# A change to a kernel

A Trainium2 kernel in raw Bass. Each change is traced through the code before it is run; then its result is given, and at the end why.

## The inputs

From the reference program:

~~~python
kernel_name = 'mk_seq_postln_d1_jaxref_r8_310f0e'
~~~

The reference program's inputs, by name, type and shape:

~~~text
L0_attn_x: float32 [16, 512, 128]
L0_attn_Wq: float32 [128, 128]
L0_attn_Wk: float32 [128, 128]
L0_attn_Wv: float32 [128, 128]
L0_attn_Wo: float32 [128, 128]
L0_attn_G1: float32 [128, 8]
L0_attn_G2: float32 [8, 128]
L0_attn_gamma: float32 [128]
L0_attn_beta: float32 [128]
L0_attn_theta: float32 [16, 1, 8]
L0_ffn_router_w: float32 [8, 128]
L0_ffn_rg: float32 [8, 128, 512]
L0_ffn_ru: float32 [8, 128, 512]
L0_ffn_rd: float32 [8, 512, 128]
L0_ffn_sg: float32 [128, 1024]
L0_ffn_su: float32 [128, 1024]
L0_ffn_sd: float32 [1024, 128]
~~~

## The kernel

This version passes the check below. Parts that the changes do not touch are left out, as marked.

~~~python
import concourse.bass as bass
from concourse import mybir
from contextlib import ExitStack
f32 = mybir.dt.float32
f32r = mybir.dt.float32r
bf16 = mybir.dt.bfloat16
i32 = mybir.dt.int32
u32 = mybir.dt.uint32
ALU = mybir.AluOpType
ACT = mybir.ActivationFunctionType
AX = mybir.AxisListType
P = 128
D = 128
B, S = 16, 512
NC = S // P
T = 64
NS = S // T - 1
# ... lines 18 to 29 left out
GROUPS = [(0, 4), (4, 4), (8, 2)]
EPS = 1e-5
EPS_RMS = 2.0 ** -23
FAR = 16384.0
TWO_PI = [6.28125, 0.0019350051879882812, 3.01991598e-07]
MAGIC = 12582912.0
PI_IN = 3.1415925
def build(nc, x, wqk, wvg, g1t, g2, wo, gamma, beta, theta, rwt, rg, ru, rd, sg, su, sd, out):
    x_v = x.rearrange("b (c p) d -> b p c d", p=P)
    out_v = out.rearrange("b (c p) d -> b p c d", p=P)
    ctx = ExitStack()
    with ctx:
        def sb(name, shape, dt=f32):
            return ctx.enter_context(nc.sbuf_tensor(name, shape, dt))
        def sem(name):
            return ctx.enter_context(nc.semaphore(name))
        xg_d = nc.dram_tensor("dispatched_rows", [SLOTS, RW], f32, kind="Internal").ap()
        sum_d = nc.dram_tensor("summed_rows", [NT, D], f32, kind="Internal").ap()
        sum_b = sum_d.rearrange("(b p c) d -> b p (c d)", b=B, p=P)
        x1_d = nc.dram_tensor("x1_rows", [LATE, P, NC * D], f32, kind="Internal").ap()
        ident = sb("ident", [P, P])
# ... lines 51 to 57 stand in the diff
        eoff = sb("eoff", [P, NC, 8])
        minus_half = sb("minus_half", [P, 8])
        gam = sb("gam", [P, D])
        bet = sb("bet", [P, D])
        empty = sb("empty", [P, CT * RW])
        zeros = sb("zeros", [P, D])
        theta_s = sb("theta_s", [P, 2])
        phase = sb("phase", [P, 1])
        COARSE, FINE = S // 32, 32
        PARTS = 2 * (COARSE + FINE)
        table = sb("table", [P, 2, S])
        rwt_s = sb("rwt_s", [P, E])
        wo_s = sb("wo_s", [P, D])
        xgT_hi = sb("xgT_hi", [P, 2, CAP], f32r)
        xgT_lo = sb("xgT_lo", [P, 2, CAP], f32r)
        we_hi = sb("we_hi", [P, 2, 2, FR], f32r)
        we_lo = sb("we_lo", [P, 2, 2, FR], f32r)
        wqk_hi, wqk_lo = we_hi[:, 1, 0], we_lo[:, 1, 0]
        wvg_hi, wvg_lo = we_hi[:, 1, 1, 0:2 * D], we_lo[:, 1, 1, 0:2 * D]
        warm = sb("warm", [P, 1])
        xin = sb("xin", [P, 2, NC, D])
# ... lines 79 to 82 left out
        QT = sb("QT", [P, 2, 2, 2, 2 * P])
# ... lines 84 to 86 left out
        Kt = sb("Kt", [P, 2, NC, 256])
        VP = sb("VP", [P, 2, NC, 512])
        EM = sb("EM", [P, 2, 2, 8, T])
        SM = sb("SM", [P, NS, 128])
        steps = SM[:].rearrange("p k n -> p (k n)")
# ... lines 92 to 139 left out
        wraw = flat(QT).rearrange("p (e g n) -> p e g n", e=2, g=2)
# ... lines 141 to 148 left out
        x1t = sb("x1t", [P, 2, NC, D])
        expert = sb("expert", [P, 1])
        second = sb("second", [P, CT])
        share = sb("share", [P, 2, CT])
        goal_i = sb("goal_i", [P, 2, CT], i32)
        mv3 = sb("mv3", [P, NB, NC, 2])
        minus_mean = sb("minus_mean", [P, NB, NC])
        rs3 = sb("rs3", [P, NB, NC])
        shift = sb("shift", [P, NB, NC])
        EB2 = ctx.enter_context(nc.psum_tensor("energy_banks", [P, 2, 512], f32))
        EG2 = ctx.enter_context(nc.psum_tensor("energy_and_gate_banks", [P, 2, 512], f32))
        banks = [ctx.enter_context(nc.psum_tensor(f"bank{i}", [P, 512], f32)) for i in range(4)]
        PB, OB, SBK, GB, UB = banks[0:2], EG2[:, 0], banks[2], EG2[:, 1], banks[3]
        AV2 = EB2[:, :, 4 * T:8 * T]
        EB = [EB2[:, 0], EB2[:, 1], GB, UB]
        ld_w = sem("weights_loaded"); ld_q = sem("wqk_loaded"); ld_g = sem("wv_g1_g2_loaded"); ld_t = sem("theta_loaded"); z_vp = sem("values_cleared"); z_qm = sem("q_by_head_cleared"); ld_x = sem("x_loaded"); c_pool = sem("pool_constants"); c_id = sem("identity")
        c_dve = sem("dve_constants"); c_sin = sem("table_ready"); c_g = sem("g1g2_product"); a_wq = sem("wqk_hi_ready"); v_wq = sem("wqk_lo_ready"); v_ang = sem("angles_ready"); a_g = sem("g1g2_copied"); a_wvg = sem("wvg_hi_ready"); v_wvg = sem("wvg_lo_ready"); a_bf = sem("before_ready"); c_warm = sem("act_table_warm")
        pe_xT = sem("x_transposed")
        pe_qk = sem("qk_projected")
        pe_vg = sem("vg_projected")
        pe_kt = sem("k_by_token")
        pe_E = sem("energies")
        pe_S = sem("state_summed")
        pe_av = sem("attention_out")
        pe_wo = sem("wo_projected")
        pe_x1T = sem("x1_transposed")
        pe_lg = sem("logits")
        pe_gt = sem("shared_gate")
        pe_up = sem("shared_up")
        pe_dn = sem("shared_down")
        a_hh = sem("hidden_hi"); v_hl = sem("hidden_lo"); a_dT = sem("down_copied"); pe_dT = sem("down_turned_back")
        a_x1h = sem("x1hi_ready"); v_x1l = sem("x1lo_ready"); a_sf = sem("shared_silu"); v_h = sem("shared_hidden"); v_xs = sem("shared_added")
        pe_pos = sem("positions")
        a_xhi = sem("xhi_ready"); a_silu = sem("silu_ready"); a_v = sem("v_ready"); a_th = sem("gate_ready")
        a_kt = sem("kt_ready"); a_out = sem("out_copied"); a_x1T = sem("x1T_ready"); a_tw = sem("route_tanh")
        v_xlo = sem("xlo_ready"); v_qk = sem("qk_turned"); v_mask = sem("energies_masked"); v_S = sem("state_masked")
        v_y = sem("gated"); v_bn = sem("stats"); v_ag = sem("moments"); v_ve = sem("variance_eps"); v_ln = sem("ln_steps")
        v_x1 = sem("x1_ready"); v_lg = sem("logits_copied"); v_rt = sem("route_steps"); v_M = sem("choices_ready")
        v_gap = sem("gap_ready"); v_slot = sem("slots_ready"); v_pos = sem("positions_read")
        v_e0 = sem("first_expert_noted"); v_tok = sem("tokens_noted")
        v_M2 = sem("mean_square_steps"); v_P = sem("slot_steps")
        g_xb = sem("x_beta"); g_r1 = sem("rstd1"); g_r2 = sem("rstd2")
        g_fill = sem("dispatch_table_filled"); g_sc = (sem("rows_dispatched_even"), sem("rows_dispatched_odd"))
        g_q0 = (sem("first_q_by_head_first"), sem("first_q_by_head_second")); g_qm = (sem("q_by_head_first"), sem("q_by_head_second"))
        sp_x1 = sem("sums_stored"); xs_free = sem("sums_kept")
        e_ld = sem("expert_weights_loaded"); e_ldx = sem("expert_rows_loaded"); e_xT = sem("e_transposed"); e_gt = sem("e_gate"); e_gu = sem("e_up"); e_dn = sem("e_down")
        e_hi = sem("e_xhi"); e_lo = sem("e_xlo"); e_silu = sem("e_silu"); e_h = sem("e_hidden"); e_y = sem("e_copied")
        e_w = sem("e_weights_split"); s_ld = sem("shared_loaded"); sd_ld = sem("shared_down_loaded_again"); s_w = sem("shared_split")
# ... lines 197 to 203 left out
        def need(eng, s, value):
            if value > 0:
                eng.wait_ge(s, value)
# ... lines 207 to 223 left out
        def q_by_head(eng, par, g2, h, loaded):
            rows = slice(16 * h, 16 * h + 16)
            eng.dma_start(QM[rows, g2, :, :, h % 2].rearrange("p t c n -> p (t c) n"),
                          QT[rows, par, g2].rearrange("p t (c n) -> p (t c) n", c=2)).then_inc(loaded, 16)
# ... lines 228 to 249 left out
        def position_bank(b):
            if no_ffn(b):
                return (UB[:] if b < B - 1 else PB[1])[:, 0:8 * NC]
            return SBK[:, P:P + 8 * NC]
# ... lines 254 to 273 left out
        def _(sp):
# ... lines 275 to 287 left out
            sp.wait_ge(c_pool, 1)
# ... lines 289 to 382 left out
        def _(gp):
# ... lines 384 to 386 left out
            g.affine_select(out=ident[:], in_=ident[:], compare_op=ALU.not_equal, fill=1.0, base=0,
                            pattern=[[-1, P]], channel_multiplier=1).then_inc(c_id, 1)
            g.memset(zeros[:], 0.0).then_inc(c_pool, 1)
            g.iota(pos_n, [[1, FINE]], base=0, channel_multiplier=0,
                   allow_small_or_imprecise_dtypes=True).then_inc(c_pool, 1)
            g.memset(bits[:], 1.0).then_inc(c_pool, 1)
            gp.wait_ge(c_pool, 3)
            g.affine_select(out=bits[:], in_=bits[:], compare_op=ALU.is_ge, fill=0.0, base=0,
                            pattern=[[-16, 8]], channel_multiplier=1).then_inc(c_pool, 1)
            gp.wait_ge(c_pool, 4)
            g.affine_select(out=bits[:], in_=bits[:], compare_op=ALU.is_ge, fill=0.0, base=7,
                            pattern=[[16, 8]], channel_multiplier=-1).then_inc(c_pool, 1)
            g.memset(causal[:], 1.0).then_inc(c_pool, 1)
            g.memset(before_f, 1.0).then_inc(c_pool, 1)
            g.memset(ones[:], 1.0).then_inc(c_pool, 1)
            g.memset(headmask[:], 1.0).then_inc(c_pool, 1)
            g.memset(minus_half[:], -0.5).then_inc(c_pool, 1)
            g.memset(seen[:], 0.0).then_inc(c_pool, 1)
            g.iota(iota8[:], [[0, 2 * NC], [1, 8]], base=0, channel_multiplier=0,
                   allow_small_or_imprecise_dtypes=True).then_inc(c_pool, 1)
            g.iota(eoff[:], [[0, NC], [CAP, 8]], base=0, channel_multiplier=0,
                   allow_small_or_imprecise_dtypes=True).then_inc(c_pool, 1)
            for n, rows in ((13, slice(0, T)), (14, slice(T, P))):
                gp.wait_ge(c_pool, n)
                g.affine_select(out=causal[rows], in_=causal[rows], compare_op=ALU.is_ge, fill=0.0, base=0,
                                pattern=[[1, T]], channel_multiplier=-1).then_inc(c_pool, 1)
# ... lines 413 to 424 stand in the diff
                   allow_small_or_imprecise_dtypes=True).then_inc(c_pool, 1)
            g.memset(expert[:], 0.0).then_inc(c_pool, 1)
            gp.wait_ge(ld_q, 16)
# ... lines 428 to 434 stand in the diff
            gp.wait_ge(z_qm, 1)
            gp.wait_ge(v_qk, 2)
            for g2 in (0, 1):
                for h in range(4, 8):
                    q_by_head(gp, 0, g2, h, g_q0[g2])
            xg_r = xg_d.rearrange("(e p j) d -> e p (j d)", e=E, p=P)
            gp.wait_ge(ld_w, 4 * 16)
            def step(b, par):
                f = b + 1
                def first_rstd(n):
                    need(gp, v_ve, 2 * n - 1)
                    g.tensor_tensor(rs[:], ve[:], minus_half[:, 0:NC], ALU.pow).then_inc(g_r1, 1)
                def split_shared(i):
                    hi, lo = (ws_hi[:, i], ws_lo[:, i]) if i < 2 else (flat(sd_hi), flat(sd_lo))
                    g.tensor_copy(hi, sraw[i]).then_inc(s_w, 1)
                    gp.wait_ge(s_w, 2 * i + 1)
                    g.tensor_tensor(lo, sraw[i], hi.bitcast(f32), ALU.subtract).then_inc(s_w, 1)
                def input_and_bias(n):
                    need(gp, ld_x, 16 * (n + 1))
                    need(gp, v_ln, 8 * (n - 1))
                    g.tensor_tensor(xb[:, n % 2], xin[:, n % 2], bet[:].unsqueeze(1).broadcast_to([P, NC, D]),
                                    ALU.add).then_inc(g_xb, 1)
                def dispatch(n, js):
                    need(gp, g_fill, P)
                    need(gp, v_slot, n - 1)
                    need(gp, v_e0, n - 1)
                    need(gp, v_tok, n - 1)
                    need(gp, a_tw, n - 1)
                    for j in js:
                        if n == B - 1 and j == 4:
                            first_rstd(B)
                        g.indirect_dma_start(out=xg_d, out_offset=bass.IndirectOffsetOnAxis(ap=slot[:, n % 2, j:j + 1], axis=0),
# ... lines 467 to 473 stand in the diff
                    if b == 1:
                        split_shared(2)
                if 3 <= b < DIRECT + 2:
                    need(gp, pe_av, 4 * b + 1)
                    dispatch(b - 1, (0,))
                    need(gp, pe_S, NS * b + 4)
                    dispatch(b - 1, (1, 2, 3))
                    first_rstd(b)
                    need(gp, pe_S, NS * b + 6)
                    dispatch(b - 1, (4, 5, 6, 7))
                elif b == DIRECT + 2:
                    need(gp, pe_av, 4 * b + 1)
                    dispatch(b - 1, (0,))
                    need(gp, pe_S, NS * b + 4)
                    dispatch(b - 1, (1,))
                    first_rstd(b)
                    need(gp, pe_av, 4 * b + 2)
                    dispatch(b - 1, (2, 3, 4))
                    need(gp, pe_S, NS * b + 6)
                    dispatch(b - 1, (5,))
# ... lines 494 to 497 left out
                elif DIRECT + 2 < b < B - 1:
                    need(gp, pe_av, 4 * b)
                    dispatch(b - 1, (0,))
                    need(gp, pe_S, NS * b + 2)
# ... lines 502 to 505 left out
                    need(gp, pe_S, NS * b + 4)
# ... lines 507 to 510 left out
                    need(gp, pe_S, NS * b + 6)
# ... lines 512 to 516 left out
                elif b == B - 1:
                    need(gp, pe_av, 4 * b)
                    dispatch(b - 1, (0,))
                    need(gp, pe_S, NS * b + 2)
# ... lines 521 to 523 left out
                    need(gp, pe_S, NS * b + 4)
# ... lines 525 to 528 left out
                    need(gp, pe_S, NS * b + 6)
                    dispatch(b - 1, (7,))
                elif b > 0 and b < 3:
# ... lines 532 to 559 left out
            def step(e, par):
# ... lines 561 to 564 left out
                for n, (t0, cnt) in enumerate(GROUPS):
                    need(gp, e_y, 3 * e + n + 1)
                    for t in range(t0, t0 + cnt):
                        g.indirect_dma_start(out=sum_d, out_offset=bass.IndirectOffsetOnAxis(ap=goal_i[:, par, t:t + 1], axis=0),
# ... lines 569 to 581 left out
        def _(act):
            a = nc.scalar
            act.wait_ge(c_pool, 1)
# ... lines 585 to 596 left out
            def copy_out(b, c, par):
                need(act, pe_av, 4 * b + c + 1)
                need(act, pe_wo, b - 1)
                a.activation(oT[:, par, P * c:P * (c + 1)].rearrange("p (s n) -> p s n", s=2), AV2[:, :, T * c:T * (c + 1)],
                             ACT.Copy).then_inc(a_out, 1)
# ... lines 602 to 630 left out
            def step(b, par):
                f, fp = b + 1, 1 - par
                front, core = within(b, -1, 14), within(b, 0, B - 1)
# ... lines 634 to 643 left out
                def keys_by_token():
                    for i in (0, 1):
                        need(act, pe_kt, 2 * f + i + 1)
                        need(act, pe_S, NS * (f - 1))
                        a.activation(Kt[:, fp, 2 * i:2 * i + 2], PB[i][:].rearrange("p (c n) -> p c n", c=2),
# ... lines 649 to 659 left out
                    for i in range(4):
                        silu(f, fp, i)
                    act.wait_ge(z_vp, 1)
                    values(f, fp, 0)
                    values(f, fp, 1)
                    input_hi(1)
                    keys_by_token()
                def first_blocks():
                    if b > 0:
                        input_hi()
                    else:
                        clear(VP[:, 1].rearrange("p c n -> p (c n)"), 4 * 512).then_inc(z_vp, 1)
                    if b > 0:
                        copy_out(b - 1, 3, 1 - par)
                    silu(f, fp, 0)
                    if b == 0:
                        silu(f, fp, 1)
                    copy_out(b, 0, par)
                    if b > 0:
                        silu(f, fp, 1)
                    silu(f, fp, 2)
# ... lines 681 to 687 stand in the diff
                    values(f, fp, 1)
                    copy_out(b, 2, par)
                    keys_by_token()
                def with_feed_forward():
                    if b == 2:
                        input_hi()
                    copy_out(b - 1, 3, 1 - par)
                    if b > 2:
                        input_hi()
                        rows_turned()
                        rows_hi()
                        if shared_turn(b - 1) is not None:
                            copy_down(shared_turn(b - 1))
                        silu(f, fp, 0)
                    else:
                        silu(f, fp, 0)
                        rows_turned()
                        rows_hi()
                    copy_out(b, 0, par)
                    if b == 2:
                        silu(f, fp, 1)
# ... lines 709 to 787 left out
                elif b < 2:
                    first_blocks()
                elif b < DIRECT + 2:
                    with_feed_forward()
                elif b < B - 1:
# ... lines 793 to 798 left out
            def vp_view(par, c):
                v = VP[:, par, c]
                return bass.AP(tensor=v.tensor, offset=v.offset, ap=[list(v.ap[0]), [128, 4], [40, 4], [1, 8]])
# ... lines 802 to 897 left out
        def _(dve):
# ... lines 899 to 901 left out
            def link(ins):
                n_c[0] += 1
                ins.then_inc(c_dve, 1)
                dve.wait_ge(c_dve, n_c[0])
            dve.wait_ge(c_pool, 5)
# ... lines 907 to 934 left out
            def turn(f, fp, i):
                dst = QT[:, fp, :, i] if i < 2 else KT[:, fp, i % 2]
                need(dve, a_silu, 4 * f + i + 1)
                need(dve, pe_av, 4 * (f - 1))
                if i < 2:
                    need(dve, g_qm[1], loads_of_q(f - 2))
                    if f == 2:
                        need(dve, g_q0[1], P // 2)
                activated, angles = sq[:, i % 2], table[:, i % 2]
                if i < 2:
                    activated, angles = (z.rearrange("p (g n) -> p g n", g=2) for z in (activated, angles))
                v.tensor_tensor(dst, activated, angles, ALU.mult).then_inc(v_qk, 1)
            def mask(b, par, c):
                if within(b, 0, B - 1):
                    need(dve, pe_av, 4 * b + c - 1)
                    for i in (0, 1):
                        need(dve, pe_E, 8 * b + 2 * c + i + 1)
                        v.tensor_tensor(EM[:, c % 2, i].rearrange("p (r h) n -> p r h n", r=2),
                                        (EG2, EB2)[i][:, :, 0:4 * T].rearrange("p r (h n) -> p r h n", h=4),
                                        causal[:].unsqueeze(1).unsqueeze(1).broadcast_to([P, 2, 4, T]), ALU.mult).then_inc(v_mask, 1)
            def mask_state(b, k):
# ... lines 956 to 962 stand in the diff
                    need(dve, pe_dT, q + 1)
                else:
                    need(dve, pe_dn, q + 1)
                need(dve, xs_free, q + 1)
                if q == 0:
                    need(dve, g_fill, P)
                v.tensor_tensor(xs[:, q % 2], rows, bank[:].rearrange("p (c d) -> p c d", c=NC), ALU.add).then_inc(v_xs, 1)
            def shared_hidden(b, f, q=None):
                q = shared_turn(b) if q is None else q
                if q is not None:
                    n = 8 * q + f
                    need(dve, a_sf, n + 1)
                    need(dve, pe_up, n + 1)
                    v.tensor_tensor(sf[:, n % SF], sf[:, n % SF], UB[:], ALU.mult).then_inc(v_h, 1)
            def hidden_lo(b, f, q=None):
                q = shared_turn(b) if q is None else q
                if q is not None:
                    n = 8 * q + f
                    need(dve, a_hh, n + 1)
                    v.tensor_tensor(hs_lo[f], sf[:, n % SF], hs_hi[:, f].bitcast(f32), ALU.subtract).then_inc(v_hl, 1)
# ... lines 983 to 1050 left out
            def read_positions(b):
                need(dve, pe_pos, b - 1)
                posb = position_bank(b).rearrange("p (c e) -> p c e", c=NC)
                v.tensor_scalar(over[:], posb, float(CAP), FAR, ALU.is_ge, ALU.mult).then_inc(v_P, 1)
# ... lines 1055 to 1070 left out
            def step(b, par):
                f, fp = b + 1, 1 - par
                front = within(b, -1, 14)
                back, route = within(b, 1, B), within(b, 2, B + 1)
# ... lines 1075 to 1081 left out
                def opening():
# ... lines 1083 to 1085 left out
                    turn(f, fp, 0)
                    table_sum(1)
                    turn(f, fp, 1)
                    turn(f, fp, 2)
                    turn(f, fp, 3)
                    input_lo(1)
                def first_blocks():
# ... lines 1093 to 1097 left out
                    turn(f, fp, 0)
                    if back:
# ... lines 1100 to 1103 left out
                    turn(f, fp, 1)
                    mask_state(b, 4)
                    if back:
# ... lines 1107 to 1110 left out
                    turn(f, fp, 2)
                    turn(f, fp, 3)
                    if back:
                        add_input(b)
                    mask_state(b, 6)
                    if back:
# ... lines 1117 to 1119 left out
                def with_feed_forward():
# ... lines 1121 to 1143 left out
                    turn(f, fp, 0)
# ... lines 1145 to 1153 left out
                    turn(f, fp, 1)
                    shared_hidden(b, 3)
                    turn(f, fp, 2)
                    turn(f, fp, 3)
# ... lines 1158 to 1170 left out
                def with_spare_pairs():
                    s0, s1 = spare_turn(b, 0), spare_turn(b, 1)
                    mask_state(b, 0)
                    if b == DIRECT + 2:
# ... lines 1175 to 1186 left out
                        turn(f, fp, 0)
# ... lines 1188 to 1190 left out
                        turn(f, fp, 1)
# ... lines 1192 to 1198 left out
                        turn(f, fp, 2)
                        turn(f, fp, 3)
# ... lines 1201 to 1210 left out
                    else:
# ... lines 1212 to 1219 left out
                        turn(f, fp, 0)
# ... lines 1221 to 1226 left out
                        turn(f, fp, 1)
                        copy_logits(b)
                        turn(f, fp, 2)
# ... lines 1230 to 1235 left out
                        turn(f, fp, 3)
# ... lines 1237 to 1274 left out
                elif b < 2:
                    first_blocks()
                elif b < DIRECT + 2:
                    with_feed_forward()
                elif b < B - 1:
# ... lines 1280 to 1330 left out
            def step(e, par):
# ... lines 1332 to 1344 left out
                def split(k, kp, groups):
                    for i in groups:
# ... lines 1347 to 1350 left out
                        cols = slice(P * t0, P * (t0 + n))
                        v.tensor_tensor(xgT_lo[:, kp, cols], PB[(3 * kp + i) % 2][:, 0:P * n],
                                        xgT_hi[:, kp, cols].bitcast(f32), ALU.subtract).then_inc(e_lo, 1)
# ... lines 1354 to 1364 left out
                def rows(n):
# ... lines 1366 to 1369 left out
                    v.tensor_tensor(ye[:, par, t0:t0 + cnt], (OB, SBK)[(n + par) % 2][:, 0:P * cnt].rearrange("p (t d) -> p t d", t=cnt),
# ... lines 1371 to 1381 left out
                rows(0)
# ... lines 1383 to 1385 left out
                rows(1)
                rows(2)
            stage2(dve, step)
            def group(g):
# ... lines 1390 to 1420 left out
                def last_sum(n, half):
                    i, cs = n % NB, slice(2 * half, 2 * half + 2)
                    if half == 0:
# ... lines 1424 to 1429 left out
                    bank = (UB, GB)[half][:, 256 * half:256 * half + 256].rearrange("p (c d) -> p c d", c=2)
                    v.tensor_tensor(ac[:, i, cs], ac[:, i, cs], bank, ALU.add).then_inc(m_sum, 1)
                    need(dve, m_sum, half + 1)
                    for c in (2 * half, 2 * half + 1):
                        v.bn_stats(st[:, c], ac[:, i, c]).then_inc(m_bn, 1)
                    need(dve, m_bn, 4 * n + 2 * half + 2)
                    for c in (2 * half, 2 * half + 1):
# ... lines 1437 to 1470 left out
        def _(pe):
# ... lines 1472 to 1477 left out
            def project(f, i):
# ... lines 1479 to 1484 left out
                elif i == 1:
# ... lines 1486 to 1488 left out
                elif i == 2:
                    need(pe, a_silu, 4 * f + 1)
                    need(pe, v_y, f - 1)
                else:
                    need(pe, a_silu, 4 * f + 2)
                    need(pe, v_lg, f - 2)
                cols = slice(P * i, P * (i + 1))
                three(PB[bank][:], wqk_hi[:, cols], wqk_lo[:, cols], xhi[:, 0], xlo[:, 0]).then_inc(pe_qk, 1)
            def down_by_column(q, parts):
                for f in parts:
                    need(pe, v_hl, 8 * q + f + 1)
                    if f == 0:
                        need(pe, v_h, 8 * (q + 1))
                    t.matmul(UB[:], sd_hi[:, f], hs_hi[:, f], start=(f == 0), stop=False)
                    t.matmul(UB[:], sd_hi[:, f], hs_lo[f], start=False, stop=False)
                    ins = t.matmul(UB[:], sd_lo[:, f], hs_hi[:, f], start=False, stop=(f == 7))
                    if f == 7:
                        ins.then_inc(pe_dn, 1)
            def down_back(q, bank):
                need(pe, a_dT, q + 1)
                for c in range(NC):
                    ins = t.transpose(bank[:, P * c:P * (c + 1)], down_T(q)[:, P * c:P * (c + 1)], ident[:])
                ins.then_inc(pe_dT, 1)
            def attend(b, par, c):
                need(pe, a_out, 4 * b + c)
# ... lines 1514 to 1525 stand in the diff
                        for j in range(4):
                            h = 4 * j + i
                            ins = t.matmul(AV2[32 * j:32 * j + 32, s, cols], VP[keys, par, c, 32 * h:32 * h + 32],
                                           EM[keys, c % 2, h % 8 // 4, h % 4 // 2 * 4 + h // 8 * 2 + h % 2],
                                           start=(2 * c + s == 0 and i == 0), stop=(i == 3))
                ins.then_inc(pe_av, 1)
            def step(b, par):
                f, fp = b + 1, 1 - par
                front, core = within(b, -1, 14), within(b, 0, B - 1)
                back, route = within(b, 1, B), within(b, 2, B + 1)
                def energies(c):
                    if c == 0:
                        need(pe, v_qk, 4 * b + 4)
                    if c % 2 == 0:
                        need(pe, g_qm[c // 2], loads_of_q(b))
                        if b == 0:
                            need(pe, g_q0[c // 2], P // 2)
                    need(pe, v_mask, 8 * b + 2 * c)
                    need(pe, a_out, 4 * b + c)
                    need(pe, a_sf, gates_before(b, c))
                    for t2 in (0, 1):
                        for s in (0, 1):
                            tok = slice(T * s, T * (s + 1))
                            for r in range(4):
                                rows = slice(32 * r, 32 * r + 32)
                                ins = t.matmul((EG2, EB2)[r // 2][T * s:T * (s + 1), r % 2, 2 * T * t2:2 * T * (t2 + 1)],
                                               KT[rows, par, t2, P * c + T * s:P * c + T * (s + 1)],
                                               QM[rows, c // 2, t2, c % 2, :, tok], start=True, stop=True)
                                if t2 == 1 and s == 1 and r % 2 == 1:
                                    ins.then_inc(pe_E, 1)
                def state(c, i):
                    k = 2 * c + i
                    if k == NS:
                        return
                    if k == 0:
                        need(pe, a_kt, 2 * b + 2)
                        need(pe, a_v, 4 * b + 4)
                        if b <= DIRECT + 2:
                            need(pe, v_pos, b)
# ... lines 1565 to 1574 stand in the diff
                    q = shared_turn(b) if q is None else q
                    n = 8 * q + f
                    ff = slice(P * f, P * (f + 1))
                    if f == 0:
                        need(pe, a_x1h, q + 1)
                        need(pe, v_x1l, q + 1)
                        need(pe, s_w, 6)
                    if q == SPARE:
                        need(pe, v_mask, masks_before_spare(b, f % 2))
                    elif f in (0, 1, 3, 6):
                        need(pe, v_mask, 8 * b + {0: 1, 1: 3, 3: 5, 6: 7}[f])
                    need(pe, a_sf, n)
                    three(GB[:], ws_hi[:, 0, ff], ws_lo[:, 0, ff], xhi[:, 1], xlo[:, 1]).then_inc(pe_gt, 1)
                def shared_up(f, q=None):
                    q = shared_turn(b) if q is None else q
                    n = 8 * q + f
                    ff = slice(P * f, P * (f + 1))
                    need(pe, v_h, n)
                    if f == 0:
                        need(pe, v_xs, q)
                    if q == SPARE:
                        need(pe, v_pos, b)
                    three(UB[:], ws_hi[:, 1, ff], ws_lo[:, 1, ff], xhi[:, 1], xlo[:, 1]).then_inc(pe_up, 1)
                def shared_pair(f, q=None):
                    shared_gate(f, q)
                    shared_up(f, q)
                def states_and_out(c):
                    if core:
                        state(c, 0)
                    if c == 1 and shared_turn(b - 1) is not None:
                        down_back(shared_turn(b - 1), UB)
                    if c > 0 and core:
                        attend(b, par, c - 1)
                    elif c == 0 and back:
                        attend(b - 1, 1 - par, 3)
                def energies_and_state(c):
                    if core:
                        energies(c)
                        state(c, 1)
                def input_turned(n=f):
                    need(pe, ld_x, 16 * (n + 1))
                    if n > 1:
                        need(pe, a_kt, 2 * n - 1)
                    for c in range(NC):
                        ins = t.transpose(input_bank(n)[:, P * c:P * (c + 1)], xin[:, n % 2, c], ident[:])
                    ins.then_inc(pe_xT, 1)
                def values_projected(i):
                    need(pe, a_silu, 4 * f + 3 + i)
                    if f == 0:
                        pe.wait_ge(v_wvg, 1)
                    for c in (0, 1):
                        tok = slice(P * (2 * i + c), P * (2 * i + c + 1))
                        ins = three_r(PB[i][:, 256 * c:256 * c + 256], tok)
                    ins.then_inc(pe_vg, 1)
                def keys_turned():
                    need(pe, v_qk, 4 * f + 4)
                    for i in (0, 1):
                        need(pe, a_v, 4 * f + 2 * i + 2)
                        need(pe, a_th, 2 * f + i + 1)
                        for c in (0, 1):
                            for half in (0, 1):
                                ins = t.transpose(PB[i][:, 256 * c + P * half:256 * c + P * half + P],
                                                  KT[:, fp, half, P * (2 * i + c):P * (2 * i + c + 1)], ident[:])
                        ins.then_inc(pe_kt, 1)
# ... lines 1639 to 1650 left out
                def first_blocks():
# ... lines 1652 to 1656 left out
                    if back:
# ... lines 1658 to 1788 left out
                elif b < 2:
                    first_blocks()
                elif b < DIRECT + 2:
                    with_feed_forward()
                elif b < B - 1:
                    with_spare_pairs()
                elif b == B - 1:
                    last_block()
            def turn_x1(b, par):
# ... lines 1798 to 1802 left out
                for c in range(NC):
                    ins = t.transpose(PB[1][:, P * c:P * (c + 1)], x1[:, par, c, 0:D], ident[:])
                ins.then_inc(pe_x1T, 1)
            def project_out(b):
                need(pe, a_out, 4 * b)
# ... lines 1808 to 1811 left out
                for c in range(NC):
                    ins = t.matmul(PB[0][:, P * c:P * (c + 1)], oT[:, (b - 1) % 2, P * c:P * (c + 1)], wo_s[:],
                                   start=True, stop=True)
                ins.then_inc(pe_wo, 1)
            def logits(b):
                need(pe, a_x1T, b - 1)
                need(pe, a_silu, 4 * last(b + 1) + 2)
                for c in range(NC):
                    ins = t.matmul(PB[1][:, 8 * c:8 * c + 8], x1T[:, P * c:P * (c + 1)], rwt_s[:], start=True, stop=True)
                ins.then_inc(pe_lg, 1)
            def positions(b):
                need(pe, v_M, 6 * (b - 2) + 3)
                if no_ffn(b):
                    need(pe, v_h, 8 * SPARE + spare_turn(b, 1) + 1)
                    need(pe, v_lg, b - 1)
                else:
                    need(pe, v_S, NS * (last(b) + 1))
                o = position_bank(b)
                t.matmul(o.rearrange("p (c e) -> p c e", c=NC), ones[:], seen[:].unsqueeze(1).broadcast_to([P, NC, 8]),
                         start=True, stop=False)
                mf = mb[:].rearrange("p c e -> p (c e)")
                for k in (1, 2, 3):
                    t.matmul(o[:, 8 * k:8 * NC], ones[:], mf[:, 0:8 * (NC - k)], start=False, stop=False,
                             skip_group_check=True)
                t.matmul(o, before[:], mf, start=False, stop=True).then_inc(pe_pos, 1)
            def three_r(dst, tok):
# ... lines 1838 to 1846 stand in the diff
                ff = slice(P * f, P * (f + 1))
                if f == 0:
                    need(pe, a_x1h, r + 1)
                    need(pe, v_x1l, r + 1)
                if r == RELOADED and f < 2:
                    (need(pe, a_sf, n), need(pe, v_mask, 8 * B))[f]
                need(pe, a_sf, n - 1)
                three((GB[:], EB2[:, 0])[f % 2], ws_hi[:, 0, ff], ws_lo[:, 0, ff], xhi[:, 1], xlo[:, 1]).then_inc(pe_gt, 1)
                need(pe, v_h, n - 1)
                if f == 0:
                    if r == RELOADED:
                        need(pe, a_dT, r)
                    else:
                        need(pe, v_xs, r)
                three((UB[:], EB2[:, 1])[f % 2], ws_hi[:, 1, ff], ws_lo[:, 1, ff], xhi[:, 1], xlo[:, 1]).then_inc(pe_up, 1)
            def spread_down(r, cs):
                need(pe, v_h, 8 * r + 7)
                need(pe, sd_ld, 16)
                for c in cs:
                    for f in range(8):
                        if c == 0 and f == 7:
                            need(pe, v_h, 8 * (r + 1))
                        ins = t.matmul(UB[:, P * c:P * (c + 1)], hs[:, f, P * c:P * (c + 1)], sd_s[:, f],
                                       start=(f == 0), stop=(f == 7))
                if NC - 1 in cs:
                    ins.then_inc(pe_dn, 1)
            def turn_again(k, rows):
                need(pe, a_x1h, RELOADED + k)
                need(pe, v_x1l, RELOADED + k)
                for c in range(NC):
                    ins = t.transpose(OB[:, P * c:P * (c + 1)], rows[:, c, 0:D], ident[:])
                ins.then_inc(pe_again, 1)
            attend(B - 1, 1, 3)
            pe.wait_ge(m_x1[1], 16)
            turn_again(0, x1t[:, 1])
            project_out(B)
            for f in range(3):
                spread_pair(RELOADED, f)
            turn_x1(B, 0)
            spread_pair(RELOADED, 3)
            logits(B)
            spread_pair(RELOADED, 4)
            spread_pair(RELOADED, 5)
            positions(B)
            down_back(SPARE, PB[0])
            spread_pair(RELOADED, 6)
            spread_pair(RELOADED, 7)
            turn_again(1, x1[:, 0])
            spread_down(RELOADED, (0, 1))
            turn_x1(B + 1, 1)
            spread_down(RELOADED, (2,))
            logits(B + 1)
            spread_down(RELOADED, (3,))
            spread_pair(AGAIN, 0)
            positions(B + 1)
            for f in range(1, 8):
                spread_pair(AGAIN, f)
            spread_down(AGAIN, (0, 1))
            def turn_late(n):
                need(pe, m_x1[1 - n % 2], 16 * ((n + 1) // 2 + 1))
                for c in range(NC):
                    ins = t.transpose(PB[1][:, P * c:P * (c + 1)], x1t[:, 1 - n % 2, c], ident[:])
                ins.then_inc(m_x1T, 1)
            def step(e, par):
                def turn_rows(k, kp, groups):
                    need(pe, e_ldx, 16 * (k + 1))
                    for i in groups:
# ... lines 1914 to 1916 left out
                        for c in range(n):
                            ins = t.transpose(PB[bank][:, P * c:P * (c + 1)], xg[:, kp, t0 + c, 0:D], ident[:])
                        ins.then_inc(e_xT, 1)
                def gate_up(n):
                    cols = slice(P * GROUPS[n][0], P * (GROUPS[n][0] + GROUPS[n][1]))
# ... lines 1922 to 1925 left out
                    for f in range(4):
                        need(pe, e_h, 12 * e + 4 * n + f - 1)
                        ff = slice(P * f, P * (f + 1))
                        for gu in (0, 1):
                            if e == 0 and n == 0 and f == 1 and gu == 1:
                                pe.wait_ge(v_xs, EARLY)
                            three(EB[2 * gu + f % 2][:, 0:w], we_hi[:, par, gu, ff], we_lo[:, par, gu, ff],
                                  xgT_hi[:, par, cols], xgT_lo[:, par, cols]).then_inc((e_gt, e_gu)[gu], 1)
                def down(n):
# ... lines 1935 to 1937 left out
                    for c in range(GROUPS[n][1]):
                        for f in range(4):
                            ins = t.matmul((OB, SBK)[hp][:, P * c:P * (c + 1)], he[:, hp, f, P * c:P * (c + 1)],
                                           wd[:, par, f], start=(f == 0), stop=(f == 3))
                    ins.then_inc(e_dn, 1)
# ... lines 1943 to 1961 left out
            def group(g):
# ... lines 1963 to 1967 left out
                for f in range(8):
                    n = 8 * r + f
                    ff = slice(P * f, P * (f + 1))
# ... lines 1971 to 1979 left out
                for c in range(NC):
                    bank = GB if g == LATE - 1 and c > 1 else UB
                    for f in range(8):
                        if c == 0 and f == 7:
                            need(pe, v_h, 8 * (r + 1))
                        ins = t.matmul(bank[:, P * c:P * (c + 1)], hs[:, f, P * c:P * (c + 1)], sd_s[:, f],
                                       start=(f == 0), stop=(f == 7))
                    if g == LATE - 1 and c == 1:
                        ins.then_inc(m_half, 1)
                ins.then_inc(pe_dn, 1)
            stage3(pe, group)
def kernel(**inputs):
# ... lines 1992 to 2000 left out
    theta = _np.broadcast_to(d["theta"].reshape(2, H // 2, 1, HD), (2, H // 2, 2, HD)).reshape(2, P).T
    arrays = {
        "x": x, "wqk": _np.concatenate([doubled(d["Wq"]), doubled(d["Wk"])], axis=1), "wv": d["Wv"],
        "g1t": d["G1"].T, "g2": d["G2"], "wo": d["Wo"], "gamma": d["gamma"], "beta": d["beta"], "theta": theta,
        "rwt": d["router_w"].T, "rg": d["rg"], "ru": d["ru"], "rd": d["rd"], "sg": d["sg"], "su": d["su"], "sd": d["sd"],
# ... lines 2006 to 2013 left out
~~~

## The check

Each version is built for the chip and then run in the instruction-level simulator with its race detector on. The run must end, and the outputs must be finite and agree with the reference within bounds. A version can fail by a data race, a semaphore race, a deadlock, NaN or inf, wrong values, a read of memory that it has not written, or a refusal by the build. The simulator fills memory that was never written with NaN and refuses most reads of bytes that still belong to an earlier tile.

## Change 1, to the kernel above

~~~diff
--- before.py
+++ after.py
@@ -51,7 +51,7 @@
         causal = sb("causal", [P, T])
         before = sb("before", [P, P], bf16)
         ones = sb("ones", [P, P], bf16)
-        headmask = sb("headmask", [P, 2, 64])
+        headmask = sb("headmask", [P, 2, 32])
         bits = sb("bits", [P, 8])
         cosine = sb("cosine", [P, 1])
         iota8 = sb("iota8", [P, 2 * NC, 8])
@@ -413,12 +413,17 @@
             gp.wait_ge(c_pool, 15)
             g.affine_select(out=before_f, in_=before_f, compare_op=ALU.is_gt, fill=0.0, base=0,
                             pattern=[[1, P]], channel_multiplier=-1).then_inc(c_pool, 1)
-            hm = headmask[:].rearrange("p t (h j) -> p t h j", h=8)
-            g.affine_select(out=hm, in_=hm, compare_op=ALU.is_ge, fill=0.0, base=0,
-                            pattern=[[0, 2], [-16, 8], [0, 8]], channel_multiplier=1).then_inc(c_pool, 1)
-            gp.wait_ge(c_pool, 17)
-            g.affine_select(out=hm, in_=hm, compare_op=ALU.is_ge, fill=0.0, base=15,
-                            pattern=[[0, 2], [16, 8], [0, 8]], channel_multiplier=-1).then_inc(c_pool, 1)
+            for n, rows in ((16, slice(0, T)), (17, slice(T, P))):
+                hm = headmask[rows].rearrange("p t (h j) -> p t h j", h=4)
+                gp.wait_ge(c_pool, n)
+                g.affine_select(out=hm, in_=hm, compare_op=ALU.is_ge, fill=0.0, base=0,
+                                pattern=[[0, 2], [-16, 4], [0, 8]], channel_multiplier=1).then_inc(c_pool, 1)
+            for n, rows in ((18, slice(0, T)), (19, slice(T, P))):
+                hm = headmask[rows].rearrange("p t (h j) -> p t h j", h=4)
+                gp.wait_ge(c_pool, n)
+                g.affine_select(out=hm, in_=hm, compare_op=ALU.is_ge, fill=0.0, base=15,
+                                pattern=[[0, 2], [16, 4], [0, 8]], channel_multiplier=-1).then_inc(c_pool, 1)
+            gp.wait_ge(c_pool, 20)
             g.iota(x1[:, 0, :, D], [[1, NC]], base=-2 * S, channel_multiplier=NC,
                    allow_small_or_imprecise_dtypes=True).then_inc(c_pool, 1)
             g.iota(x1[:, 1, :, D], [[1, NC]], base=-S, channel_multiplier=NC,
@@ -428,7 +433,7 @@
             gp.wait_ge(a_wq, 1)
             g.tensor_tensor(wqk_lo, sq[:, 0], wqk_hi.bitcast(f32), ALU.subtract).then_inc(v_wq, 1)
             g.memset(empty[:], 0.0).then_inc(c_pool, 1)
-            gp.wait_ge(c_pool, 22)
+            gp.wait_ge(c_pool, 24)
             g.memset(empty[:].rearrange("p (j w) -> p j w", w=RW)[:, :, D:D + 1], NOWHERE).then_inc(c_pool, 1)
             gp.wait_ge(a_wvg, 1)
             g.tensor_tensor(wvg_lo, wvg_s, wvg_hi.bitcast(f32), ALU.subtract).then_inc(v_wvg, 1)
@@ -467,7 +472,7 @@
                                              in_=x1[:, n % 2, j % NC, :], in_offset=None, bounds_check=SLOTS - 1,
                                              oob_is_err=False).then_inc(g_sc[n % 2], 16)
                 if b in (1, 2):
-                    gp.wait_ge(c_pool, 23)
+                    gp.wait_ge(c_pool, 25)
                     gp.wait_ge(g_qm[1], loads_of_q(b))
                     for e in (range(2) if b == 1 else range(2, E)):
                         gp.dma_start(xg_r[e], empty[:]).then_inc(g_fill, 16)
@@ -681,7 +686,7 @@
                     copy_out(b, 1, par)
                     silu(f, fp, 3)
                     if b == 0:
-                        act.wait_ge(c_pool, 23)
+                        act.wait_ge(c_pool, 25)
                         a.activation(before[:], before_f, ACT.Copy).then_inc(a_bf, 1)
                         act.wait_ge(z_vp, 2)
                     values(f, fp, 0)
@@ -956,7 +961,7 @@
                 if within(b, 0, B - 1) and k < NS:
                     need(dve, pe_S, NS * b + k + 1)
                     need(dve, pe_av, 4 * (b - 1) + (k + 1) // 2 + 1)
-                    v.tensor_tensor(SM[:, k], SBK[:, 0:128], headmask[:].rearrange("p t n -> p (t n)"),
+                    v.tensor_tensor(SM[:, k, 0:64], SBK[:, 0:64], headmask[:].rearrange("p t n -> p (t n)"),
                                     ALU.mult).then_inc(v_S, 1)
             def shared_add(q, rows, bank=UB):
                 if q <= SPARE:
@@ -1514,12 +1519,15 @@
                 need(pe, v_S, NS * b + 2 * c + 1)
                 need(pe, v_mask, 8 * b + 2 * c + 2)
                 cols = slice(T * c, T * (c + 1))
-                for s in (0, 1):
-                    k = 2 * c + s
-                    for half in (0, 1):
-                        if k > 0:
-                            t.matmul(AV2[T * half:T * half + T, s, cols], SM[:, k - 1, T * half:T * half + T],
-                                     QT[:, par, c // 2, half, P * (c % 2) + T * s:P * (c % 2) + T * (s + 1)], start=True, stop=False)
+                for turn in (1, 0):
+                    for s in (0, 1):
+                        k, j = 2 * c + s, (s + turn) % 2
+                        rows = slice(T * j, T * j + T)
+                        for half in (0, 1):
+                            if k > 0:
+                                o = T * half + 32 * j
+                                t.matmul(AV2[o:o + 32, s, cols], SM[rows, k - 1, 32 * half:32 * half + 32],
+                                         QT[rows, par, c // 2, half, P * (c % 2) + T * s:P * (c % 2) + T * (s + 1)], start=True, stop=False)
                 for i in range(4):
                     for s in (0, 1):
                         keys = slice(T * s, T * (s + 1))
@@ -1565,10 +1573,10 @@
                     need(pe, v_S, NS * b + k)
                     tok = slice(T * i, T * (i + 1))
                     for half in (0, 1):
-                        for j in (0, 1):
-                            ins = t.matmul(SBK[64 * j:64 * j + 64, T * half:T * half + T],
-                                           Kt[tok, par, c, P * half + 64 * j:P * half + 64 * j + 64],
-                                           v_rows(par, c, half, tok), start=(k == 0 and half == 0), stop=True,
+                        for j in range(4):
+                            ins = t.matmul(SBK[32 * j:32 * j + 32, 32 * half:32 * half + 32],
+                                           Kt[tok, par, c, P * half + 32 * j:P * half + 32 * j + 32],
+                                           v_rows(par, c, half, j // 2, tok), start=(k == 0 and half == 0), stop=True,
                                            skip_group_check=True)
                     ins.then_inc(pe_S, 1)
                 def shared_gate(f, q=None):
@@ -1838,9 +1846,9 @@
                 t.matmul(dst, xhi[:, 0, tok], wvg_hi, start=True, stop=False)
                 t.matmul(dst, xhi[:, 0, tok], wvg_lo, start=False, stop=False)
                 return t.matmul(dst, xlo[:, 0, tok], wvg_hi, start=False, stop=True)
-            def v_rows(par, c, half, tok):
+            def v_rows(par, c, half, j, tok):
                 v = VP[tok, par, c]
-                return bass.AP(tensor=v.tensor, offset=v.offset + 256 * half, ap=[list(v.ap[0]), [128, 2], [40, 4], [1, 8]])
+                return bass.AP(tensor=v.tensor, offset=v.offset + 256 * half + 128 * j, ap=[list(v.ap[0]), [40, 4], [1, 8]])
             stage1(pe, step)
             def spread_pair(r, f):
                 n = 8 * r + f
~~~

### Trace

1. The hunks in order.
 - `headmask` shrinks from [P,2,64] to [P,2,32], so it takes less SBUF.
 - The Pool constants: two selects on `headmask` become four, over rows 0:64 and 64:128. A wait for `c_pool` 20 is added.
 - The `empty` wait goes from 22 to 24.
 - The fill wait goes from 23 to 25.
 - The ScalarE wait before `before` goes from 23 to 25.
 - `mask_state` reads `SBK[:, 0:64]` and writes `SM[:, k, 0:64]`.
 - `attend`: K=128, M=64 state matmuls become K=64, M=32 ones, in `turn in (1, 0)` order, into `AV2`.
 - `state`: two M=64, N=64 matmuls per half become four M=32, N=32 ones into `SBK`.
 - `v_rows` takes a group index `j`.

2. The `c_pool` count. The printed increments are zeros 1, `pos_n` 2, bits 3 (`wait_ge(c_pool, 3)` agrees), the bits selects 4 and 5, causal 6, `before_f` 7, ones 8, headmask 9, `minus_half` 10, seen 11, `iota8` 12, `eoff` 13, the causal selects 14 and 15, and `before_f` 16. Before the change, headmask gave 17 and 18, the x1 iotas 19 and 20, expert 21 and empty 22, then 23. Now the four selects give 17 to 20, the iotas 21 and 22, expert 23, and the first `empty` memset 24. `gp.wait_ge(c_pool, 24)` and both waits for 25 match exactly. No wait asks for more than is given.

3. Order among the selects. The first pair waits for 16 and 17. The headmask memset is increment 9, made by the same engine and covered. The second pass waits for 18 and then 19. Each row half was selected by 17 or 18, so its write is complete before it is read and rewritten. The Trainium skill warns that Pool instructions do not order the Q7 cores, and these waits answer that.

4. Is the mask right on rows 64:128? The passing causal selects use `base=0` for both `slice(0, T)` and `slice(T, P)`, and need the same triangle in each, so the channel index counts from the operand's start. For local p the first select keeps p - 16h >= 0 and the second keeps 15 - p + 16h >= 0, so p//16 == h for h = 0..3. Row 64 keeps h=0, which is head 4 of the half. Row 127 keeps h=3, head 7. This agrees with groups of four heads.

5. Does VectorE read `headmask` before it is finished? DVE's printed wait is only `c_pool` 5, and lines 907-934 are left out. The data path closes it. `wqk_lo` is written by `g.tensor_tensor(wqk_lo, ...)`, which stands after `gp.wait_ge(c_pool, 20)`. `project` reads `wqk_lo`; its wait on `v_wq` is in omitted lines but serves an unchanged read. From there the chain runs `pe_qk`, silu, `v_qk`, `pe_kt`, `a_kt` 2, `pe_S`, and `mask_state` waits for `pe_S`. All four selects therefore precede the first mask read. Other waits on `c_pool` in omitted lines cannot be judged.

6. State shapes. With half=0, j=0: `SBK[0:32, 0:32]` takes `Kt[tok, par, c, 0:32]` (heads 0,1) and `v_rows(par, c, 0, 0, tok)` (heads 0..3). With j=3: rows 96:128, K columns 96:128 (heads 6,7), values with j//2=1 at offset 128 (heads 4..7). With half=1, j=2: offset 256+128=384, heads 12..15, columns 32:64. The largest value element is 384+120+7=511, inside the 512 of a chunk. Output N is 32 and rhs is [4,8], so the counts agree. A 64-row operand with a 32-partition output already appears in the V matmuls of `attend`.

7. Accumulation flags in SBK. At k=0, half=0, four starts each clear one quadrant of the bank. Half 1 has start false and columns 32:64, whose bits are clear, so it overwrites. For k=1..6 every column 0:64 has its bit set and adds. Positions use columns 128:160 and wait for `v_S, NS * (last(b) + 1)` or use another bank, so a later start does not cut a running state. Row tiles alternate with i, yet `need(pe, v_S, NS * b + k)` separates consecutive k.

8. The mask. `SM[:, k, 0:64]` has 64 columns, SBK gives 64, and headmask flattened gives 2*32=64. Column 32*half+8h+n holds the same head in all three. Does anything read SM columns 64:128? `attend` reads `32 * half:32 * half + 32`, at most 64, so those columns are no longer needed there.

9. Values in `attend`. For half=1, j=1: rows 64:128 of SM and QT hold heads 12..15, and o = 64+32 = 96. The local matmul for j'=3 writes `AV2[96:128]` for h = 12+i. The row sets coincide. Contracting over 64 rows loses nothing, since the other 64 rows were masked to zero for those columns. Over the two turns j takes both values for each s, so o covers 0, 32, 64 and 96 in each bank.

10. Flags in AV2. Each state matmul starts its own quadrant once. For k>0 the local matmuls have start false and add onto bits set for those 64 columns. Clearing the quadrant's other bits reaches finished columns of earlier c and energies that were written with `start=True, stop=True` and already masked, by `need(pe, v_mask, 8 * b + 2 * c + 2)`. For c=0, s=0, k=0 there is no state matmul and i==0 starts all four quadrants. For c=3, s=1, k-1=6 needs `v_S` NS*b+7, which the wait gives.

11. Do different row tiles meet in one PSUM bank? s selects the bank. For c=1 the order is: rows 64:128 into bank 0 quadrants 1,3; rows 0:64 into bank 1 quadrants 0,2; rows 0:64 into bank 0 quadrants 0,2; rows 64:128 into bank 1 quadrants 1,3. For c=0 the bank 0 parts drop out, so rows 0:64 into bank 1 quadrants 0,2 are followed directly by rows 64:128 into bank 1 quadrants 1,3. The Trainium skill, under PSUM bank collisions, measures the error for two row tiles in one bank × quadrant. It also quotes a vendor guide that forbids different row tiles on the same bank at once. Here adjacent writes use different quadrants, so the measured case is missed, but the broader wording is not met by a semaphore.

12. Same quadrant, different row tile: bank 0 quadrant 1 is written by rows 64:128 in turn 1, and later by the local i=0, s=0, j=1 matmul on rows 0:64. Between them stands turn 0, s=1, on the same array tile (64,32). It cannot stream until the first one has left that tile. The skill also states that matmuls start and complete in program order. For bank 1 quadrant 0 the turn 1 writer on tile (0,0) is followed by bank 0 work on tile (0,0) before rows 64:128 write there. The overlap closes on each path, including c=0, where the four local bank 0 matmuls stand between.

13. Waits for other engines are unchanged: `pe_S` and `pe_av` still increment once per call on the last matmul, and `v_S` once per k. No count drifts and no cycle is added.

14. Weighing. Counters, masks, layouts and flags agree. The riskiest new access is the state matmul whose row tile differs from its neighbour's in the same AV2 bank. `o = T * half + 32 * j` with `turn in (1, 0)` keeps adjacent ones in different quadrants. What remains is a bank-level rule being applied to them, or a stale count in an omitted line. The forecast is a pass.

Verdict before the run: it passes the check (chance of passing: 75 in 100).

### Result

The version failed with a data race.

~~~text
PsumBankConflict: PSUM bank conflict (core 0): PE WRITE(energy_banks) and the earlier PE WRITE(energy_banks) both use PSUM bank 1, partitions 0-31, and nothing orders them: the earlier instruction is PE instruction #88 and engine PE is only synchronized with PE instructions through #76. PSUM collision: two Tensor Engine matmuls from different row tiles (stationary operands at SBUF partitions 0 and 64, tiling mode 64x32) write the same PSUM bank quadrant (partitions 0-31 and 0-31) without ordering. The PE array runs different row tiles of one tiling mode concurrently; on trn2 this is NRT error 1004 (PSUM_COLLISION) at 4 or more fp32 columns per matmul and silently wrong sums at 1-2 columns.
Prior Instruction I-7708 :  PE Matmult wait:S[energies_masked]>=2 out=[dt.float32@energy_banks_set+768:[[1024, 32], [1, 64]]] in=[dt.float32@QT_set+64:[[2048, 64], [1, 64]], dt.float32@SM_set:[[896, 64], [1, 32]]] start_tensor_calc=True stop_tensor_calc=False tile_size=(64, 32) tile_position=(0, 0) 
Current Instruction I-7716 :  PE Matmult out=[dt.float32@energy_banks_set+768:[[1024, 32], [1, 64]]] in=[dt.float32@EM_set+131072:[[2048, 64], [1, 64]], dt.float32@VP_set+262144:[[4096, 64], [1, 32]]] start_tensor_calc=False stop_tensor_calc=False tile_size=(64, 32) tile_position=(64, 0) 
~~~

## Trying a fix

The message names two writes of `AV2` bank s=1, quadrant 0: I-7708 from SBUF partition 0 and I-7716 from partition 64. For c=0 the new `attend` issues four state matmuls, 7708 to 7711, then four local ones for s=0, then the s=1, j=0 local: 7716. PE is synchronized only through #76, before #88. The change to `rows` with K=64 put the state matmuls in the local ones' 64x32 mode, on the opposite row tile for half the quadrants; K=128 had used no such tile. Step 12 saw these pairs but took queue order for enough. From c=1 bank 0, quadrants 1 and 3, has the slip too. A completion wait between both loops covers every pair; no reordering aligns them, since each bank needs both row halves.

~~~diff
--- before.py
+++ after.py
@@ -171,4 +171,5 @@
         pe_S = sem("state_summed")
         pe_av = sem("attention_out")
+        pe_carried = sem("state_applied")
         pe_wo = sem("wo_projected")
         pe_x1T = sem("x1_transposed")
@@ -1527,6 +1528,8 @@
                             if k > 0:
                                 o = T * half + 32 * j
-                                t.matmul(AV2[o:o + 32, s, cols], SM[rows, k - 1, 32 * half:32 * half + 32],
-                                         QT[rows, par, c // 2, half, P * (c % 2) + T * s:P * (c % 2) + T * (s + 1)], start=True, stop=False)
+                                ins = t.matmul(AV2[o:o + 32, s, cols], SM[rows, k - 1, 32 * half:32 * half + 32],
+                                               QT[rows, par, c // 2, half, P * (c % 2) + T * s:P * (c % 2) + T * (s + 1)], start=True, stop=False)
+                ins.then_inc(pe_carried, 1)
+                need(pe, pe_carried, 4 * b + c + 1)
                 for i in range(4):
                     for s in (0, 1):
~~~

Every `attend` has a state matmul, even c=0 through s=1, so `pe_carried` rises once per call and `4 * b + c + 1` follows the count of `pe_av`. The wait covers all state writes before any local one. Earlier local writes are already closed by `a_out`, and consecutive `state` calls by `v_S`. One more semaphore should fit. The remaining risk is a stale `c_pool` count or another fault in left-out lines; a pass is likely. Chance of passing: 85 in 100.

The patched version passed the check.

The passing run confirms that the wait orders the pair. It cures the fault: a completion count now stands between the state and the local matmuls. It orders more than the fault needs, as the count also covers the turn 0 matmuls, which share the row tile of the local ones in their bank and need no such wait. By the printed code an increment on the last turn 1 matmul would serve. The patched version was not run on a chip.

## Why change 1 failed

The Trainium skill's PSUM page decides the case: different row tiles may not write one bank × quadrant at the same time, and the ordering is left to software. Before the change each bank's local writes came from one row tile, and the state matmuls spanned all 128 rows in another tile shape. The skill measured error 1004 for unordered pairs; whether the intervening matmul on tile (0,0) keeps this pair apart on a chip was not run.

The trace in hindsight. Step 12 went wrong. It found the exact pair and dismissed it: "the turn 1 writer on tile (0,0) is followed by bank 0 work on tile (0,0) before rows 64:128 write there". It took an intervening matmul on the same tile, plus in-order start and completion, for synchronization. The page that step 11 cites leaves this ordering to software, and the check accepted the pair only once a semaphore ordered it.

The printed code showed no `need` between the state loop and `for i in range(4)`. Step 11 concluded too much: from adjacent writes alone it said that "the measured case is missed". Its note that no semaphore meets the broader wording should have raised the risk. Step 14 then weighed only adjacent matmuls, although the pair stands eight instructions apart.

To carry over. When a full-height matmul is split into row tiles that write a PSUM bank × quadrant another row tile of the same tiling mode also writes, look for a wait or an explicit drain that orders every such pair, not only adjacent ones; matmul program order does not satisfy this checker.
